# A change to a kernel

A Trainium2 kernel in raw Bass. Each change is traced through the code before it is run; then its result is given, and at the end why.

## The inputs

From the reference program:

~~~python
kernel_name = 'mk_decoder_postln_d4_seqx_r4_11e1e7'
~~~

The reference program's inputs, by name, type and shape:

~~~text
x: float32 [2, 1024, 256]
ctx_1024: float32 [2, 77, 256]
mask_S2_ik0: int32 [77]
mask_BxS2_bf0: bool [2, 77]
mask_Bx1xSxS2_ik1: int32 [2, 1, 1024, 77]
L0_attn_w_i: float32 [256]
L0_attn_w_f: float32 [256]
L0_attn_w_h: float32 [256]
L0_xattn_qkv_w: float32 [768, 256]
L0_xattn_proj_w: float32 [256, 256]
L0_xattn_proj_b: float32 [256]
L0_ffn_W_exp: float32 [256, 1024]
L0_ffn_b_exp: float32 [1024]
L0_ffn_up_weights: float32 [10, 512, 2, 2]
L0_ffn_up_bias: float32 [1024]
L0_ffn_down_weights: float32 [10, 512, 2, 2]
L0_ffn_W_con: float32 [1024, 256]
L0_ffn_b_con: float32 [256]
L0_ffn_down_bias: float32 [256]
L1_attn_Wq: float32 [256, 256]
L1_attn_bq: float32 [256]
L1_attn_Wk: float32 [256, 256]
L1_attn_bk: float32 [256]
L1_attn_Wv: float32 [256, 256]
L1_attn_bv: float32 [256]
L1_attn_Wo: float32 [256, 256]
L1_attn_bo: float32 [256]
L1_xattn_Wq: float32 [256, 256]
L1_xattn_Wk: float32 [256, 256]
L1_xattn_Wv: float32 [256, 256]
L1_xattn_Wo: float32 [256, 256]
L1_ffn_Wr: float32 [256, 8]
L1_ffn_Wg: float32 [8, 256, 512]
L1_ffn_Wu: float32 [8, 256, 512]
L1_ffn_Wd: float32 [8, 512, 256]
L1_ffn_Sg: float32 [256, 512]
L1_ffn_Su: float32 [256, 512]
L1_ffn_Sd: float32 [512, 256]
L2_attn_Wq: float32 [16, 16]
L2_attn_Wk: float32 [16, 16]
L2_attn_Wv: float32 [16, 16]
L2_attn_W_out: float32 [256, 256]
L2_attn_b_out: float32 [256]
L2_xattn_Wq: float32 [256, 64]
L2_xattn_bq: float32 [64]
L2_xattn_Wk: float32 [256, 64]
L2_xattn_bk: float32 [64]
L2_ffn_gate_W: float32 [256, 8]
L2_ffn_W1: float32 [8, 256, 128]
L2_ffn_b1: float32 [8, 128]
L2_ffn_W2: float32 [8, 128, 256]
L2_ffn_b2: float32 [8, 256]
L2_ffn_Ws1: float32 [256, 128]
L2_ffn_bs1: float32 [128]
L2_ffn_Ws2: float32 [128, 256]
L2_ffn_bs2: float32 [256]
L2_ffn_route_scale: float32 []
L3_attn_Wq: float32 [256, 256]
L3_attn_Wk: float32 [256, 256]
L3_attn_Wv: float32 [256, 256]
L3_attn_Wo: float32 [256, 256]
L3_xattn_Wq: float32 [256, 256]
L3_xattn_Wk: float32 [256, 256]
L3_xattn_Wv: float32 [256, 256]
L3_xattn_Wo: float32 [256, 256]
L3_ffn_router_w: float32 [256, 16]
L3_ffn_router_b: float32 [16]
L3_ffn_w1: float32 [16, 256, 512]
L3_ffn_b1: float32 [16, 512]
L3_ffn_w2: float32 [16, 512, 256]
L3_ffn_b2: float32 [16, 256]
~~~

## The kernel

This version passes the check below. Parts that the changes do not touch are left out, as marked.

~~~python
from contextlib import ExitStack
import concourse.bass as bass
from concourse import mybir
F32 = mybir.dt.float32
F32R = mybir.dt.float32r
BF16 = mybir.dt.bfloat16
I32 = mybir.dt.int32
U8 = mybir.dt.uint8
U32 = mybir.dt.uint32
ALU = mybir.AluOpType
ACT = mybir.ActivationFunctionType
AX = mybir.AxisListType
P = 128
D = 256
KT = D // P
NB = 2
S = 1024
T = NB * S
NT = T // P
CH = 512
NCH = T // CH
M = 77
# ... lines 23 to 39 left out
def named(**items):
    return type("Named", (), items)
def sems(nc, names):
    return named(**{n: nc.alloc_semaphore(f"{n}_{tag()}") for n in names.split()})
def sbuf(nc, st, name, shape, dt=F32):
    return st.enter_context(nc.sbuf_tensor(f"{name}_{tag()}", shape, dt))
def sbuf_right(nc, st, name, shape, dt=F32):
    return st.enter_context(nc.sbuf_tensor(f"{name}_{tag()}", shape, dt, side="right"))
def psum(nc, st, name, shape, dt=F32):
    return st.enter_context(nc.psum_tensor(f"{name}_{tag()}", shape, dt))
# ... lines 50 to 53 left out
def constants(nc, env, st, dram):
# ... lines 55 to 59 left out
    def load_x(sp, i):
        k, b = i // NB, i % NB
        sp.dma_start(env.xT[:, k, b * S:(b + 1) * S], dram.xT[k * P:(k + 1) * P, b * S:(b + 1) * S]).then_inc(x_in[i], 16)
# ... lines 63 to 70 left out
    def run(pool):
# ... lines 72 to 110 left out
    return named(load_x=load_x, load_pads=load_pads, pads=pads, run=run, minus=minus, x_in=x_in,
                 ident_shaped=s.ident_shaped, minus_shaped=s.minus_shaped)
def attention_front(nc, env, st, dram, w_count, folded=False):
# ... lines 114 to 116 left out
    first = sbuf_right(nc, st, "first", [P, 2, 2, S], F32R)
# ... lines 118 to 121 left out
    loaded = [n for n in ("bq", "bk") if n in dram]
# ... lines 123 to 125 left out
    def load(sp):
        for i, n in enumerate(("bq", "bk")):
            if n in dram:
                sp.dma_start(bias[:, i, :], dram[n]).then_inc(s.bias_ready, 16)
        if bv is not None:
            sp.dma_start(bv[:, :], dram["bv"].partition_broadcast(P)).then_inc(s.bv_loaded, 16)
# ... lines 132 to 136 left out
    def fold(pe, bank):
# ... lines 138 to 160 left out
    def keep(act, bank, i, stored):
# ... lines 162 to 199 left out
def plain_front(nc, env, st, w_count):
    dense = sbuf_right(nc, st, "dense", [P, 2, S])
    first = sbuf_right(nc, st, "first", [P, 2, S])
# ... lines 203 to 206 left out
    def load(sp):
        pass
# ... lines 209 to 222 left out
    def keep(act, bank, i, stored):
# ... lines 224 to 245 left out
    return named(dense=dense, first=first, s=s, load=staticmethod(load), clear=staticmethod(clear), project=staticmethod(project),
                 keep=staticmethod(keep), lower=None, copy=staticmethod(copy), copy_keys=staticmethod(copy_keys),
                 copy_queries=staticmethod(copy_queries), await_copies=staticmethod(await_copies))
def row_norm(nc, env, products, rows=None, kept=True, ahead=None, masks=None, route=None, front=None):
# ... lines 250 to 254 left out
    with ExitStack() as st:
# ... lines 256 to 267 left out
        if masks:
            ahead, make = masks(st)
# ... lines 270 to 383 left out
        def _(act):
# ... lines 385 to 397 left out
            for q in range(NT // 2):
# ... lines 399 to 403 left out
                if front and q in (3, 4, 5, 7):
                    front.keep(act, front_ps[:, :], (3, 4, 5, 7).index(q), s.stored)
            store(NT - 2)
            store(NT - 1)
def turned(env, y):
    def products(pe, t, out, kept):
        for k in range(KT):
            mm = pe.matmul(out[:, k * P:(k + 1) * P], y(k, t), env.ident[:, :], start=(k == 0), stop=kept,
                           skip_group_check=True)
        return mm
    return products
# ... lines 415 to 426 stand in the diff
    seeds = sbuf(nc, st, "seeds", [P, 2, SUB])
    spots = sbuf(nc, st, "spots", [P, 2, P // SUB])
    spread = sbuf(nc, st, "spread", [P, len(FOLDS), NB8, P])
    up_rows = sbuf(nc, st, "up_rows", [P, NB8, D + 1])
    down_rows = sbuf(nc, st, "down_rows", [P, NB8, D])
# ... lines 432 to 442 stand in the diff
    def steps_done(i):
        return 4 * (i + 1) + i // STEPS + 1
    def load(sp):
        def up_coefs(first, n):
            for i in range(first, first + n):
                if i >= RU:
                    sp.wait_ge(s.u_step, steps_done(i - RU))
                sp.dma_start(coef_u[:, i % RU], dram["coef"][i]).then_inc(u_ready[i % RU], 16)
        def down_coefs(first, n):
            for i in range(first, first + n):
                if i >= RD:
                    sp.wait_ge(s.d_step, steps_done(i - RD))
                sp.dma_start(coef_d[:, i % RD], dram["coef"][2 * STEPS + i]).then_inc(d_ready[i % RD], 16)
        begin.load_x(sp, 0)
        down_coefs(0, 1)
        up_coefs(0, 1)
        begin.load_x(sp, 1)
        down_coefs(1, 1)
# ... lines 461 to 479 stand in the diff
        sp.dma_start(down_rows[:, :, :], dram["fold_down"].rearrange("(f n) d -> n f d", n=P)).then_inc(s.down_back, 16)
        sp.wait_ge(s.up_kept, 2)
        sp.dma_start(dram["fold_up"].rearrange("(f n) d -> n f d", n=P), up_rows[:, :, :]).then_inc(s.up_stored, 16)
# ... lines 483 to 496 stand in the diff
        by_high = env.ident[:, :].rearrange("p (c i) -> p c i", i=P // SUB)
        dve.tensor_reduce(seeds[:, 0, :], by_low.rearrange("p a j -> p j a"), AX.X, ALU.add).then_inc(s.marked, 1)
        dve.tensor_reduce(spots[:, 0, :], by_low, AX.X, ALU.add).then_inc(s.marked, 1)
        dve.tensor_reduce(seeds[:, 1, :], by_high, AX.X, ALU.add).then_inc(s.marked, 1)
        dve.tensor_reduce(spots[:, 1, :], by_high.rearrange("p c i -> p i c"), AX.X, ALU.add).then_inc(s.marked, 1)
        dve.wait_ge(s.marked, 4)
    def chain(eng, n):
        high, down = n in (1, 2), n // 2
        y, tmp = small[:, down], part[:, down]
        step, done = (s.d_step, s.down_spread) if down else (s.u_step, s.up_spread)
        eng.tensor_copy(y, over(seeds[:, int(high), :], NB8)).then_inc(step, 1)
        for t in range(STEPS):
            i = n % 2 * STEPS + t
            stride = 2 ** (STEPS - 1 - t if down else t)
            now = coef_d[:, i % RD] if down else coef_u[:, i % RU]
# ... lines 512 to 514 left out
            if down:
                eng.wait_ge(d_ready[i % RD], 16 * (i // RD + 1))
            else:
                eng.wait_ge(u_ready[i % RU], 16 * (i // RU + 1))
            eng.wait_ge(step, steps_done(i) - 4)
            for x in range(2):
                eng.tensor_tensor(pairs(tmp, x), pairs(y, 1 - x), pairs(par, x), ALU.mult).then_inc(step, 1)
            eng.wait_ge(step, steps_done(i) - 2)
            eng.tensor_tensor(y, y, own, ALU.mult).then_inc(step, 1)
# ... lines 524 to 537 left out
    def run(pool):
# ... lines 539 to 544 left out
    def products(pe):
# ... lines 546 to 551 left out
        pe.wait_ge(s.up_spread, 1)
        for f in range(NB8):
            mm = pe.matmul(B[:, f, :], spread[:, 0, f, :], up_rows[:, f, 0:D], start=True, stop=True)
        mm.then_inc(s.first_up, 1)
# ... lines 556 to 559 left out
        pe.wait_ge(s.down_spread, 2)
        pe.wait_ge(s.down_back, 16)
        pe.wait_ge(s.up_kept, 2)
        for f in range(NB8):
            mm = pe.matmul(A[:, f, :], spread[:, 3, f, :], down_rows[:, f, :], start=(f % 2 == 0), stop=True, skip_group_check=True)
        mm.then_inc(s.second_down, 1)
        pe.wait_ge(s.up_spread, 2)
# ... lines 567 to 572 left out
        pe.wait_ge(begin.minus_shaped, 1)
        pe.wait_ge(s.con_high, 1)
        for f in range(NB8):
            mm = pe.matmul(A[:, f, :], begin.minus[:, :], fold.con_hi[:, f, :].bitcast(F32), start=False, stop=True, skip_group_check=True)
        mm.then_inc(s.con_left, 1)
        pe.wait_ge(s.con_low, 1)
# ... lines 579 to 589 stand in the diff
    def keep_first_up(act):
        act.wait_ge(s.first_up, 1)
        act.wait_ge(s.first_bias, 1)
        act.activation(up_rows[:, :, 0:D], B[:, :, :], ACT.Copy).then_inc(s.up_kept, 1)
        act.activation(up_rows[:, :, D], A[:, 0, 0:NB8], ACT.Copy).then_inc(s.up_kept, 1)
    def keep_down_high(act):
        act.wait_ge(s.second_down, 1)
        act.activation(fold.con_hi[:, :, :], A[:, :, :], ACT.Copy).then_inc(s.con_high, 1)
    def keep_down_low(act):
        act.wait_ge(s.con_left, 1)
        act.activation(fold.con_lo[:, :, :], A[:, :, :], ACT.Copy).then_inc(s.con_low, 1)
    def keep_up_high(act):
        act.wait_ge(s.second_up, 1)
        act.activation(high_w, up_w, ACT.Copy).then_inc(s.w_high, 1)
    def keep_up_low(act):
        act.wait_ge(s.w_left, 1)
        act.activation(low_w, up_w, ACT.Copy).then_inc(s.w_low, 1)
# ... lines 607 to 615 stand in the diff
        h_out = sbuf(nc, st, "h_out", [P, KT, T])
        s = sems(nc, "loaded negated abs_done exp_done ln_done relu_done soft_done diff_done gates_done half_done sig_done "
                         "top_done v_done scanned")
        with ExitStack() as inner:
            mag = sbuf(nc, inner, "mag", [P, 2, 2, S])
            relu = sbuf(nc, inner, "relu", [P, 2, 2, S])
            diff = h_out[:, :, :].rearrange("p k (b s) -> p (k b) s", b=NB)
            gate = sbuf(nc, inner, "gate", [P, 2, 2, S])
# ... lines 624 to 630 stand in the diff
            def _(sp):
                for n in "fih":
                    sp.dma_start(w[n][:, :], dram["w_" + n]).then_inc(s.loaded, 16)
                beside.load(sp)
            @block.gpsimd
            def _(pool):
                begin.run(pool)
                beside.run(pool)
            @block.tensor
            def _(pe):
                beside.products(pe)
            @block.scalar
            def _(act):
                def sides(n):
# ... lines 645 to 647 left out
                    act.wait_ge(begin.x_in[n], 16)
                    if n >= 2:
                        act.wait_ge(s.diff_done, n - 1)
                    for a, g in enumerate("fi"):
                        act.activation(mag[:, z, a, :], x, ACT.Abs, scale=w[g][:, k:k + 1]).then_inc(s.abs_done, 1)
                    for a, g in enumerate("fi"):
                        act.activation(relu[:, z, a, :], x, ACT.Relu, scale=neg[g][:, k:k + 1]).then_inc(s.relu_done, 1)
# ... lines 655 to 660 left out
                def gates(n):
# ... lines 662 to 665 left out
                    act.activation(low[:, z, :], env.xT[:, k, b * S:(b + 1) * S], ACT.Sigmoid, scale=w["h"][:, k:k + 1]).then_inc(s.sig_done, 1)
# ... lines 667 to 670 left out
                    act.activation(gate[:, z, 0, :], diff[:, n, :], ACT.Sigmoid, scale=-1.0).then_inc(s.gates_done, 1)
                act.wait_ge(s.loaded, 48)
# ... lines 673 to 679 left out
                beside.first_down(act)
                sides(2)
                beside.first_up(act)
# ... lines 683 to 688 left out
                beside.down_high(act)
                gates(1)
                beside.down_low(act)
# ... lines 692 to 699 stand in the diff
                dve.wait_ge(s.loaded, 48)
                for g in "fi":
                    dve.tensor_scalar(neg[g][:, :], w[g][:, :], -1.0, None, ALU.mult).then_inc(s.negated, 1)
# ... lines 703 to 709 left out
                def hidden(n):
                    k, b = items[n]
                    dve.wait_ge(begin.x_in[n], 16)
                    dve.tensor_scalar(hid[:, n % 2, :], env.xT[:, k, b * S:(b + 1) * S], w["h"][:, k:k + 1], 0.5, ALU.mult, ALU.add)\
                       .then_inc(s.half_done, 1)
                def scan(n):
# ... lines 716 to 722 left out
                    dve.tensor_tensor(hid[:, z, :], hid[:, z, :], gate[:, z, 1, :], ALU.mult).then_inc(s.v_done, 1)
                    dve.wait_ge(s.v_done, n + 1)
                    dve.wait_ge(s.gates_done, 2 * n + 2)
                    dve.tensor_tensor_scan(h_out[:, k, b * S:(b + 1) * S], gate[:, z, 0, :], hid[:, z, :], 0.0,
                                           ALU.mult, ALU.add).then_inc(s.scanned, 1)
                beside.chain(dve, 2)
                hidden(0)
                hidden(1)
# ... lines 731 to 736 stand in the diff
                for n in range(len(items)):
                    if n >= 2:
# ... lines 739 to 760 stand in the diff
        inv = sbuf(nc, st, "inv", [P, UNITS, QT])
        pr = sbuf(nc, st, "pr", [P, UNITS, QT, M])
# ... lines 763 to 771 stand in the diff
            block = inner.enter_context(nc.Block())
# ... lines 773 to 783 stand in the diff
            @block.tensor
            def _(pe):
                def scores(u):
                    if u >= 2:
                        pe.wait_ge(s.sub_done, u - 1)
                    b = u * QT // HT
                    for t in range(QT):
                        tok = (u * QT + t) * P
                        for k in range(KT):
                            mm = pe.matmul(score_ps[:, u % 2, t, 0:M], env.xT[:, k, tok:tok + P], qkT[:, k, b * M:(b + 1) * M],
                                           start=(k == 0), stop=(k == KT - 1), skip_group_check=True)
                    mm.then_inc(s.score_ready, 1)
                def turn(u):
                    pe.wait_ge(s.exp_done, u + 1)
                    if u >= 2:
                        pe.wait_ge(s.turned_kept, u - 1)
                    for t in range(QT):
                        mm = pe.transpose(turn_ps[0:M, u % 2, t, :], pr[:, u, t, :], env.ident[:, :])
# ... lines 802 to 808 stand in the diff
                        if n >= 2 and i % 2 == 0:
                            pe.wait_ge(s.out_kept, 2 * (n - 1))
# ... lines 811 to 836 stand in the diff
                        scores(u + 2)
                    if u + 1 < UNITS:
                        turn(u + 1)
                    outputs(u)
            @block.scalar
            def _(act):
                def exponent(u):
                    act.wait_ge(s.sub_done, u + 1)
                    act.activation(pr[:, u], sc[:, u % 2], ACT.Exp, scale=scale).then_inc(s.exp_done, 1)
                def keep_outputs(u):
                    act.wait_ge(s.inv_done, u + 1)
                    for t in range(QT):
# ... lines 849 to 851 left out
                        act.activation(o[:, i, :], out_ps[:, n % 2, i % 2, :], ACT.Copy, scale=inv[:, u, t:t + 1]).then_inc(s.out_kept, 1)
# ... lines 853 to 859 left out
            def _(dve):
                def soften(u):
                    dve.wait_ge(s.score_ready, u + 1)
                    dve.tensor_reduce(rowmax[:, u, :], score_ps[:, u % 2, :, 0:M], AX.X, ALU.max).then_inc(s.max_done, 1)
                    dve.wait_ge(s.max_done, u + 1)
                    if u >= 2:
                        dve.wait_ge(s.exp_done, u - 1)
                    dve.tensor_tensor(sc[:, u % 2], score_ps[:, u % 2, :, 0:M], last(rowmax[:, u, :], M), ALU.subtract)                       .then_inc(s.sub_done, 1)
                def weigh(u):
                    dve.wait_ge(s.exp_done, u + 1)
                    dve.tensor_reduce(rowsum[:, u, :], pr[:, u], AX.X, ALU.add).then_inc(s.sum_done, 1)
                    dve.wait_ge(s.sum_done, u + 1)
                    dve.reciprocal(inv[:, u, :], rowsum[:, u, :]).then_inc(s.inv_done, 1)
# ... lines 873 to 890 stand in the diff
                        soften(u + 2)
                    if u + 1 < UNITS:
                        weigh(u + 1)
# ... lines 894 to 897 left out
        def proj(pe, t, out, kept):
# ... lines 899 to 903 left out
        row_norm(nc, env, proj, rows=rows, kept=False)
def butterfly_ffn(nc, env, dram, fold, ahead, front):
    NF = FF // P
    with ExitStack() as st:
        x_hi, x_lo = (room[:, :, :, :].rearrange("p a b s -> p (a b s)").rearrange("p (k t) -> p k t", k=KT) for room in (front.parts, front.first))
# ... lines 909 to 1014 left out
def stacked_attention(nc, env, dram, kind, scale, w_count, front, ahead=None):
# ... lines 1016 to 1031 left out
    wq, wk, wv = env.w3[:, 0], env.w3[:, 1], env.w3[:, 2]
# ... lines 1033 to 1085 left out
    with ExitStack() as st:
# ... lines 1087 to 1089 left out
        with ExitStack() as inner:
# ... lines 1091 to 1250 left out
            def _(pe):
# ... lines 1252 to 1287 left out
                def group(step, p, c):
                    pack = steps[step % nS] if step is not None else []
                    chunk = chunks[c % nC] if c is not None else []
                    if pack:
                        g = step // nS
                        if step:
                            pe.wait_ge(s.exp_done, 2 * (step - 1) + p + 1)
                        if p == 0 and opens[step % nS]:
                            pe.wait_ge(c_loaded[half_of[step % nS]], 32 * (g + 1))
                    if chunk:
                        gm = c // nC
                        if p == 0 and c in (0, TH):
                            front.await_copies(pe, c // TH)
                        elif p == 0 and c % nC == 0:
                            pe.wait_ge(*stacks_done(gm))
                        t, k0, k1, _ = chunk[0]
                    for side in range(2 if pack else 0):
                        j, lo, hi, _ = pack[0]
                        rows = slice(64 * side, 64 * (side + 1))
                        mm = pe.matmul(st_ps[:, p, side, 0:hi - lo], stack_of(1, g)[rows, p, j * P:(j + 1) * P], stack_of(0, g)[rows, p, lo:hi],
                                       start=True, stop=True, skip_group_check=True)
                        if side:
                            mm.then_inc(s.s_ready, 1)
                    for side in range(2 if chunk else 0):
                        key = ("piece", c, 2 * (1 - p) + side)
                        room(key)
                        rows = slice(64 * side, 64 * side + HP)
                        pe.matmul(spot(key)[:, 0:k1 - k0], stack_of(0, gm)[rows, 1 - p, t * P:(t + 1) * P],
                                  stack_of(1, gm)[rows, 1 - p, k0:k1], start=True, stop=True, skip_group_check=True).then_inc(s.dve_filled, 1)
# ... lines 1317 to 1378 left out
            def _(act):
                def keep(what, k, x):
# ... lines 1381 to 1400 left out
                def keep_values(k, x):
                    key = ("values", k, x)
                    act.wait_ge(s.act_filled, filled(key))
                    if k >= 2:
                        act.wait_ge(s.av_done, 2 * nS * (k - 1))
                    act.activation(v[:, k % 2, 2 * x:2 * x + 2, :, 0:HD], spot(key)[:, 0:D].rearrange("p (i h d) -> p i h d", i=2, h=H // 2),
                                   ACT.Copy).then_inc(s.act_freed, 1)
# ... lines 1408 to 1436 left out
            def _(dve):
                def pieces(c, heads):
                    g, i = divmod(c, nC)
                    for a in heads:
# ... lines 1441 to 1445 left out
                        if kind == "causal" and k1 == (t + 1) * P:
                            dve.tensor_tensor_reduce(out=masked[:, a, 0:k1 - k0], in0=spot(key)[:, 0:k1 - k0], in1=env.causal_wide[:, CH - (k1 - k0):],
                                                     scale=1.0, scalar=-3e38, op0=ALU.add, op1=ALU.max,
# ... lines 1449 to 1452 left out
                def keep_values(k, x):
                    key = ("values", k, x)
                    m = units[2 * k][1] // 2
                    dve.wait_ge(s.dve_filled, filled(key))
                    if k >= 2:
                        dve.wait_ge(s.av_done, 2 * nS * (k - 1))
                    dve.tensor_tensor(v[:, k % 2, 2 * x:2 * x + 2, :, 0:HD], spot(key)[:, 0:D].rearrange("p (i h d) -> p i h d", i=2, h=H // 2),
                                      over(bv[:, m * P:(m + 1) * P], 2).rearrange("p i (h d) -> p i h d", h=H // 2), ALU.add)\
                       .then_inc(s.dve_freed, 1)
# ... lines 1462 to 1479 left out
                def turned(step):
                    hc = step // nS * HALVES + half_of[step % nS]
                    dve.wait_ge(s.av_done, step + 1)
                    if hc:
                        dve.wait_ge(s.divided, hc)
                    dve.transpose(byq[:, :], acc[:, :]).then_inc(s.turned, 1)
                    dve.wait_ge(s.turned, hc + 1)
                    dve.reciprocal(inv[:, :], byq[:, :].rearrange("p (n r) -> p n r", r=2 * HD)[:, :, HD]).then_inc(s.inverted, 1)
# ... lines 1488 to 1517 left out
        row_norm(nc, env, project, ahead=ahead)
def self_attention(nc, env, dram, kind, scale, w_count, front, ahead=None, masks=None):
# ... lines 1520 to 1532 left out
    wq, wk, wv = env.w3[:, 0], env.w3[:, 1], env.w3[:, 2]
# ... lines 1534 to 1584 left out
    with ExitStack() as st:
# ... lines 1586 to 1588 left out
        with ExitStack() as inner:
# ... lines 1590 to 1693 left out
            def _(pe):
# ... lines 1695 to 1716 left out
                def group(step, p, c):
# ... lines 1718 to 1820 left out
            def _(act):
                def keep(what, k, x):
# ... lines 1823 to 1833 left out
                def keep_values(b, x):
                    key = ("values", b, x)
                    act.wait_ge(s.act_filled, filled(key))
                    act.activation(v[:, b, x, :, 0:HD], spot(key)[:, 0:D].rearrange("p (h d) -> p h d", h=H), ACT.Copy)\
                       .then_inc(s.act_freed, 1)
# ... lines 1839 to 1861 left out
            def _(dve):
# ... lines 1863 to 1900 left out
                def keep_values(b, x):
                    key = ("values", b, x)
                    dve.wait_ge(s.dve_filled, filled(key))
                    dve.tensor_tensor(v[:, b, x, :, 0:HD], spot(key)[:, 0:D].rearrange("p (h d) -> p h d", h=H),
                                      bv[:, :].rearrange("p (h d) -> p h d", h=H), ALU.add).then_inc(s.dve_freed, 1)
# ... lines 1906 to 1923 left out
                def turned(step):
                    hc = step // nS * HALVES + half_of[step % nS]
                    dve.wait_ge(s.av_done, step + 1)
                    if hc:
                        dve.wait_ge(s.divided, hc)
                    dve.transpose(byq[:, :], acc[:, :]).then_inc(s.turned, 1)
                    dve.wait_ge(s.turned, hc + 1)
                    dve.reciprocal(inv[:, :], byq[:, :].rearrange("p (n r) -> p n r", r=2 * HD)[:, :, HD]).then_inc(s.inverted, 1)
# ... lines 1932 to 1960 left out
        row_norm(nc, env, project, ahead=ahead, masks=masks)
def cross_attention(nc, env, dram, kind, hd, scale, weights, w_count, mask=None, ahead=None, route=None, split=None, early=None):
    G = HD // hd
# ... lines 1964 to 1973 left out
    WQ = NX // 2 * DR
    W = NX * P
    flat = weights
    wq = flat[:, 0:KT * WQ].rearrange("p (k n) -> p k n", k=KT)
    wk = flat[:, KT * WQ:KT * (WQ + W)].rearrange("p (k n) -> p k n", k=KT)
# ... lines 1979 to 1985 left out
    with ExitStack() as st:
        wo = sbuf(nc, st, "wo", [P, KT, D]) if G == 1 else None
        o = sbuf(nc, st, "o", [P, KT, T])
        with ExitStack() as inner:
# ... lines 1990 to 2047 left out
            def _(pe):
                def keys(u):
                    for k in range(KT):
                        mm = pe.matmul(st_ps[:, u, 0:NB * M], wk[:, k, u * P:(u + 1) * P], env.ctxT[:, k, :],
                                       start=(k == 0), stop=(k == KT - 1))
                    mm.then_inc(s.k_ready, 1)
                def values():
                    for b in range(NB):
                        for k in range(KT):
                            rows = env.ctxT[:, k, b * M:(b + 1) * M]
                            if G == 1:
                                mm = pe.matmul(max_ps[0:M, 0, b * D:(b + 1) * D], rows, wv[:, k, :], start=(b == 0 and k == 0),
                                               stop=(k == KT - 1), skip_group_check=True)
                            else:
                                mm = pe.matmul(max_ps[0:M, 0, b * D + k * P:b * D + (k + 1) * P], rows, env.ident[:, :],
                                               start=(b == 0 and k == 0), stop=True, skip_group_check=True)
                    mm.then_inc(s.v_ready, 1)
# ... lines 2065 to 2160 left out
            def _(act):
                def keep(n, h):
# ... lines 2163 to 2170 left out
                def keys(u):
                    act.wait_ge(s.k_ready, u + 1)
                    act.activation(kT[:, u].rearrange("p b m -> p (b m)"), st_ps[:, u, 0:NB * M], ACT.Identity, bias=bk[:, u:u + 1])\
                       .then_inc(s.k_kept, 1)
# ... lines 2175 to 2200 left out
            def _(dve):
# ... lines 2202 to 2212 left out
                def evacuate(g, h, gg):
                    b, u = units[g]
                    n = (g * HALVES + h) * G + gg
                    half, group = (gg, u) if G == 2 else (u % 2, u // 2)
# ... lines 2217 to 2265 left out
def expert_split(nc, st, dram, NG, per, F):
# ... lines 2267 to 2269 left out
    def opened(inner):
        raw = sbuf(nc, inner, "raw", [P, NG, NWE])
        s = sems(nc, "loaded0 loaded1 loaded2 hi_done lo_done")
        loaded = (s.loaded0, s.loaded1, s.loaded2)
        def load(sp):
            for e in range(NG):
                up = raw[:, e, 0:KT * per * F].rearrange("p (k f) -> p k f", k=KT)
                sp.dma_start(up, dram["W1"][e].rearrange("(k p) f -> p k f", p=P)).then_inc(loaded[e], 16)
                down = raw[:, e, KT * per * F:].rearrange("p (f n) -> p f n", n=D)
                sp.dma_start(down, dram["W2"][e].rearrange("(f p) n -> p f n", p=P)).then_inc(loaded[e], 16)
        def keep(act, e):
# ... lines 2281 to 2285 left out
        return named(load=staticmethod(load), keep=staticmethod(keep), lower=staticmethod(lower))
    return named(hi=hi, lo=lo, NG=NG, per=per, F=F, opened=staticmethod(opened))
def dense_moe(nc, env, dram, E, topk, split, ahead, opening):
# ... lines 2289 to 2294 left out
    with ExitStack() as st:
        y = sbuf(nc, st, "y", [P, KT, T])
        y_bias = sbuf(nc, st, "y_bias", [P, KT])
        with ExitStack() as inner:
# ... lines 2299 to 2337 left out
            def _(sp):
# ... lines 2339 to 2347 left out
                for q in range(TURNS // HV):
                    c, e = divmod(q, NG)
                    first = 0 if q else 1
# ... lines 2351 to 2404 left out
            def _(act):
                def keep(j):
# ... lines 2407 to 2486 left out
def routed_moe(nc, env, dram, E, K, F, glu, shared, out=None, ahead=None, front=None, early=None):
# ... lines 2488 to 2502 left out
    RU = 8 if glu else 6
# ... lines 2504 to 2511 left out
    with ExitStack() as st:
# ... lines 2513 to 2529 left out
        begin = sbuf(nc, st, "begin", [P, E])
# ... lines 2531 to 2578 left out
        A = psum(nc, st, "A", [P, 4, CH])
# ... lines 2580 to 2607 left out
        def down_rows(j):
# ... lines 2609 to 2817 left out
        def _(act_e):
# ... lines 2819 to 2832 left out
            def keep(u):
# ... lines 2834 to 2845 left out
            for j in range(NBLK):
# ... lines 2847 to 2855 left out
                else:
# ... lines 2857 to 2864 left out
                    if j < 2:
                        act_e.wait_ge(s.gT_ready, j + 1)
                        for a in range(2):
                            at = j * (T // 2) + a * CH
                            kept = act_e.activation(gT[:, at:at + CH], A[0:E, 1 + 2 * a, :], ACT.Copy)
# ... lines 2870 to 3060 left out
def decoder(nc, d, out, stages=STAGES):
    def group(prefix):
        return {n[len(prefix):]: a for n, a in d.items() if n.startswith(prefix)}
    def space(prefix):
        return named(**group(prefix))
    with ExitStack() as st:
        env = named(
            w_ready=nc.alloc_semaphore("w_ready"), wide=sbuf(nc, st, "wide", [P, d["L1x_W"].shape[1]]), pad_dram=d["pad_mask"],
# ... lines 3069 to 3076 left out
        env.causal_qk = env.causal_wide[:, CH - P:]
        env.w3 = env.wide[:, 0:3 * KT * D].rearrange("p (a k n) -> p a k n", a=3, k=KT)
        env.fold = env.w3[:, 0, 1, 0:P]
        env.logits = env.wide[:, 3 * KT * D:3 * KT * D + NT * 16]
        def weights_of(prefix):
            def load(sp):
                for i, n in enumerate(("Wq", "Wk", "Wv")):
                    sp.dma_start(env.w3[:, i], d[prefix + n].rearrange("(k p) n -> p k n", p=P)).then_inc(env.w_ready, 16)
            return load
        def shared_weights(prefix):
            def load(sp):
                for i, n in enumerate(("Wq", "Wk", "Wv")):
                    sp.dma_start(env.w3[:, i, 0, 0:P], d[prefix + n]).then_inc(env.w_ready, 16)
            return load
        def layer0_and_first_attentions():
            right = ExitStack()
            with ExitStack() as ws:
# ... lines 3094 to 3106 stand in the diff
        def cross_weights(prefix, to):
            def load(sp):
                sp.dma_start(to, d[prefix + "W"]).then_inc(env.w_ready, 16)
            return load
        def first_attentions(front, right):
            stacked_attention(nc, env, group("L1a_"), "causal", float(HD ** -0.5), 48, front, ahead=cross_weights("L1x_", env.wide[:, :]))
            right.close()
        def first_routed(right):
            with ExitStack() as ws:
                w = sbuf(nc, ws, "w", [P, 4, d["L1f_S"].shape[1]])
                shared_loaded = nc.alloc_semaphore("shared_loaded")
                def load(sp):
                    sp.dma_start(w[:, 3, :], d["L1f_S"]).then_inc(shared_loaded, 16)
                cross_attention(nc, env, group("L1x_"), "xcausal", HD, float(HD ** -0.5), env.wide[:, :], 64,
                                route=named(Wr=d["L1f_Wr"], E=8, b=None), early=load)
                front = attention_front(nc, env, right, group("L2a_"), 112, folded=True)
                with nc.cleanup_on_exit():
                    routed_moe(nc, env, group("L1f_"), 8, 2, 512, True, True, ahead=shared_weights("L2a_"), front=front, early=named(w=w, loaded=shared_loaded))
            return front
        def routed_and_middle_attentions():
# ... lines 3127 to 3130 left out
            mask = named(qk=staticmethod(lambda b, t: env.pad_qk[:, b, :]), kq=staticmethod(lambda b: env.pad_kq[:, b, :]))
# ... lines 3132 to 3139 left out
        def last_attentions(front, right):
            with ExitStack() as ms:
# ... lines 3142 to 3144 left out
                def masks(st):
# ... lines 3146 to 3148 left out
                    def load(sp):
                        cross_weights("L3x_", wx[:, :])(sp)
                        for b in range(NB):
                            sp.dma_start(raw_qk[:, b], d["mask_qk"][b].rearrange("(t p) m -> p t m", p=P)).then_inc(s.qk_loaded, 16)
                        for b in range(NB):
                            sp.dma_start(raw_kq[:, b, :], d["mask_kq"][b]).then_inc(s.kq_loaded, 16)
# ... lines 3155 to 3162 left out
                mask = named(qk=staticmethod(lambda b, t: seen_qk[:, b, t, :]), kq=staticmethod(lambda b, lo, hi: seen_kq[:, b, lo:hi]))
# ... lines 3164 to 3173 left out
def layouts(i):
# ... lines 3175 to 3231 left out
    for p, q in (("L1x_", "L1_xattn_"), ("L3x_", "L3_xattn_")):
        wq, wk, wv = (a[q + n].T for n in ("Wq", "Wk", "Wv"))
# ... lines 3234 to 3282 left out
~~~

## The check

Each version is built for the chip and then run in the instruction-level simulator with its race detector on. The run must end, and the outputs must be finite and agree with the reference within bounds. A version can fail by a data race, a semaphore race, a deadlock, NaN or inf, wrong values, a read of memory that it has not written, or a refusal by the build. The simulator fills memory that was never written with NaN and refuses most reads of bytes that still belong to an earlier tile. The race detector takes semaphore waits and drains, with what follows from them, as order. Queue order serves between TensorE's matmuls and transposes, except in the row-tile case below; on another engine it does not order a compute instruction's write after an earlier compute instruction's read, whatever the distance. It also counts as data races, when nothing orders them, two engines on one PSUM bank and 32-partition quadrant, reads included; two matmuls from different row tiles of one tiling mode into one bank and quadrant; and two Pool instructions in which different Q7 cores both read or both write the same 16 partitions, the cores being counted from each operand's start partition. A wait on an engine's compute instruction covers its earlier compute instructions. Most reads of SBUF or PSUM bytes last written under another tensor's name are refused, padding included.

## Change 1, to the kernel above

~~~diff
--- before.py
+++ after.py
@@ -415,12 +415,12 @@
 FF = 1024
 NS = 10
 FOLDS = ("up_low", "up_high", "down_high", "down_low")
-def folding(nc, env, st, dram, fold, begin):
+def folding(nc, env, st, dram, fold, begin, wide):
     SUB = 32
     NB8 = FF // P
     STEPS = 5
     coef_u = env.w3[:, :, :, :].rearrange("p i o (f j) -> p i o f j", j=SUB)
-    RU, RD = 3, 6
+    RU, RD = 3, 4
     coef_d = sbuf(nc, st, "coef_d", [P, RD, 2, NB8, SUB])
     small = sbuf(nc, st, "small", [P, 2, NB8, SUB])
     part = sbuf(nc, st, "part", [P, 2, NB8, SUB])
@@ -432,11 +432,11 @@
     ups = sbuf(nc, st, "ups", [P, 3, NB8])
     A = psum(nc, st, "A", [P, NB8, D])
     B = psum(nc, st, "B", [P, NB8, D])
-    s = sems(nc, "coef_u0 coef_u1 coef_u2 coef_d0 coef_d1 coef_d2 coef_d3 coef_d4 coef_d5 u_step d_step up_loaded down_loaded up_bias_loaded marked up_spread down_spread "
+    s = sems(nc, "coef_u0 coef_u1 coef_u2 coef_d0 coef_d1 coef_d2 coef_d3 u_step d_step up_loaded down_loaded up_bias_loaded marked up_spread down_spread "
                  "first_up first_bias second_up second_bias first_down second_down up_kept bias_kept bias_done down_kept "
                  "up_stored up_back bias_stored bias_back down_stored down_back con_high con_low con_left w_high w_low w_left x_loaded")
     u_ready = (s.coef_u0, s.coef_u1, s.coef_u2)
-    d_ready = (s.coef_d0, s.coef_d1, s.coef_d2, s.coef_d3, s.coef_d4, s.coef_d5)
+    d_ready = (s.coef_d0, s.coef_d1, s.coef_d2, s.coef_d3)
     up_w = B[:, :, :].rearrange("p (k a) (b n) -> p k (a b) n", k=KT, b=2)
     high_w = fold.up_hi[:, :, :].rearrange("p k (n r) -> p k r n", r=NB8)
     low_w = fold.up_lo[:, :, :].rearrange("p k (n r) -> p k r n", r=NB8)
@@ -461,19 +461,20 @@
         up_coefs(1, 1)
         down_coefs(2, 2)
         up_coefs(2, 1)
+        sp.dma_start(down_rows[:, :, :], dram["W_con"]).then_inc(s.down_loaded, 16)
+        begin.load_x(sp, 2)
         down_coefs(4, 1)
-        sp.dma_start(down_rows[:, :, :], dram["W_con"]).then_inc(s.down_loaded, 16)
         up_coefs(3, 1)
-        begin.load_x(sp, 2)
         begin.load_x(sp, 3)
         up_coefs(4, 1)
         sp.dma_start(up_rows[:, :, :], dram["W_expT"]).then_inc(s.up_loaded, 16)
         sp.dma_start(ups[:, 0, :], dram["up_bias"]).then_inc(s.up_bias_loaded, 16)
         up_coefs(5, 1)
-        down_coefs(5, 5)
+        down_coefs(5, 4)
         up_coefs(6, 2)
         sp.wait_ge(s.down_kept, 1)
         sp.dma_start(dram["fold_down"].rearrange("(p r) d -> p r d", p=P), down_rows[:, :, :]).then_inc(s.down_stored, 16)
+        down_coefs(9, 1)
         up_coefs(8, 1)
         begin.load_pads(sp)
         sp.wait_ge(s.down_stored, 16)
@@ -483,14 +484,15 @@
         up_coefs(9, 1)
         sp.wait_ge(s.up_stored, 16)
         sp.dma_start(up_rows[:, :, :], dram["fold_up"].rearrange("(p r) d -> p r d", p=P)).then_inc(s.up_back, 16)
+        sp.wait_ge(s.up_spread, 2)
+        wide.load(sp)
         sp.dma_start(env.x[:, :, :], dram["x"].rearrange("(t p) d -> p t d", p=P)).then_inc(s.x_loaded, 16)
-        sp.dma_start(env.ctxT[:, :, :], dram["ctxT"].rearrange("(k p) t -> p k t", p=P)).then_inc(s.x_loaded, 16)
         sp.wait_ge(s.bias_done, 1)
         sp.dma_start(dram["fold_bias"].rearrange("(p r) -> p r", p=P), ups[:, 1, :]).then_inc(s.bias_stored, 16)
         sp.wait_ge(s.bias_stored, 16)
         sp.dma_start(fold.up_b[:, :], dram["fold_bias"].rearrange("(f n) -> n f", n=P), allow_slow_non_contiguous=True).then_inc(s.bias_back, 16)
         sp.wait_ge(s.bias_back, 16)
-        sp.wait_ge(s.x_loaded, 32)
+        sp.wait_ge(s.x_loaded, 16)
     def marks(dve):
         dve.wait_ge(begin.ident_shaped, 1)
         by_low = env.ident[:, :].rearrange("p (a j) -> p a j", j=SUB)
@@ -579,11 +581,15 @@
         for r in range(NB8):
             mm = pe.matmul(A[:, 0, r:r + 1], spread[:, 1, r, :], up_rows[:, r, D:D + 1], start=True, stop=True)
         mm.then_inc(s.second_bias, 1)
+        pe.wait_ge(s.bias_kept, 1)
+        wide.keys(pe, A)
         pe.wait_ge(s.w_high, 1)
         for k in range(KT):
             for r in range(NB8):
                 mm = pe.matmul(up_w[:, k, r, :], begin.minus[:, :], high_w[:, k, r, :].bitcast(F32), start=False, stop=True, skip_group_check=True)
         mm.then_inc(s.w_left, 1)
+        wide.queries(pe, A)
+        wide.values(pe, A)
     def keep_first_down(act):
         act.wait_ge(s.first_down, 1)
         act.activation(down_rows[:, :, :], A[:, :, :], ACT.Copy).then_inc(s.down_kept, 1)
@@ -607,9 +613,9 @@
     def keep_second_bias(act):
         act.wait_ge(s.second_bias, 1)
         act.activation(ups[:, 2, :], A[:, 0, 0:NB8], ACT.Copy).then_inc(s.bias_kept, 1)
-    return named(load=load, marks=marks, chain=chain, run=run, products=products, first_up=keep_first_up, first_down=keep_first_down,
+    return named(A=A, load=load, marks=marks, chain=chain, run=run, products=products, first_up=keep_first_up, first_down=keep_first_down,
                  down_high=keep_down_high, down_low=keep_down_low, up_high=keep_up_high, up_low=keep_up_low, second_bias=keep_second_bias)
-def min_gru(nc, env, dram, weights, fold, ahead, first):
+def min_gru(nc, env, dram, weights, fold, wide, first):
     with ExitStack() as st:
         w = {n: sbuf(nc, st, f"w_{n}", [P, KT]) for n in "fih"}
         neg = {n: sbuf(nc, st, f"neg_{n}", [P, KT]) for n in "fi"}
@@ -624,7 +630,7 @@
             low = sbuf(nc, inner, "low", [P, 2, S])
             hid = sbuf(nc, inner, "hid", [P, 2, S])
             begin = constants(nc, env, inner, first)
-            beside = folding(nc, env, inner, weights, fold, begin)
+            beside = folding(nc, env, inner, weights, fold, begin, wide)
             block = inner.enter_context(nc.Block())
             items = [(k, b) for k in range(KT) for b in range(NB)]
             @block.sync
@@ -692,8 +698,11 @@
                 gates(2)
                 beside.up_high(act)
                 beside.second_bias(act)
+                wide.keep_keys(act, beside.A)
                 gates(3)
                 beside.up_low(act)
+                wide.keep_queries(act, beside.A)
+                wide.keep_values(act, beside.A)
             @block.vector
             def _(dve):
                 beside.marks(dve)
@@ -731,6 +740,7 @@
                 soften(0)
                 soften(1)
                 begin.pads(dve)
+                wide.mark(dve)
                 beside.chain(dve, 3)
                 soften(2)
                 soften(3)
@@ -739,22 +749,66 @@
                         dve.wait_ge(s.scanned, n - 1)
                         hidden(n)
                     scan(n)
-        row_norm(nc, env, turned(env, lambda k, t: h_out[:, k, t * P:(t + 1) * P]), ahead=ahead)
-def wide_cross(nc, env, dram, loaded):
+        row_norm(nc, env, turned(env, lambda k, t: h_out[:, k, t * P:(t + 1) * P]))
+def wide_keys(nc, env, st, dram, ctxT):
+    NK = NB * M
+    wkT, wq, wvT = env.w3[:, 0], env.w3[:, 1], env.w3[:, 2]
+    mask_i = sbuf(nc, st, "mask_i", [M, 1], I32)
+    keep = sbuf(nc, st, "keep", [M, 1])
+    keyT = sbuf(nc, st, "keyT", [P, KT, NK])
+    qkT = sbuf(nc, st, "qkT", [P, KT, NK])
+    v = sbuf(nc, st, "v", [M, NB, D])
+    s = sems(nc, "loaded mask_loaded kept key_ready key_kept qk_ready qk_kept v_ready")
+    def load(sp):
+        sp.dma_start(mask_i[:, :], dram["mask"].rearrange("(m a) -> m a", a=1)).then_inc(s.mask_loaded, 16)
+        for i, n in enumerate(("wkT", "wq", "wvT")):
+            sp.dma_start(env.w3[:, i], dram[n].rearrange("(k p) n -> p k n", p=P)).then_inc(s.loaded, 16)
+        sp.dma_start(env.ctxT[:, :, :], ctxT.rearrange("(k p) t -> p k t", p=P)).then_inc(s.loaded, 16)
+    def mark(dve):
+        dve.wait_ge(s.mask_loaded, 16)
+        dve.tensor_scalar(keep[:, :], mask_i[:, :], 0, None, ALU.not_equal).then_inc(s.kept, 1)
+    def keys(pe, A):
+        pe.wait_ge(s.loaded, 64)
+        for m in range(KT):
+            for k in range(KT):
+                mm = pe.matmul(A[:, 2 * m, 0:NK], wkT[:, k, m * P:(m + 1) * P], env.ctxT[:, k, :], start=(k == 0), stop=(k == KT - 1))
+        mm.then_inc(s.key_ready, 1)
+    def keep_keys(act, A):
+        act.wait_ge(s.key_ready, 1)
+        for m in range(KT):
+            kept = act.activation(keyT[:, m, :], A[:, 2 * m, 0:NK], ACT.Copy)
+        kept.then_inc(s.key_kept, 1)
+    def queries(pe, A):
+        pe.wait_ge(s.key_kept, 1)
+        for m in range(KT):
+            for k in range(KT):
+                mm = pe.matmul(A[:, 4 + 2 * m, 0:NK], wq[:, k, m * P:(m + 1) * P], keyT[:, k, :], start=(k == 0), stop=(k == KT - 1))
+        mm.then_inc(s.qk_ready, 1)
+    def keep_queries(act, A):
+        act.wait_ge(s.qk_ready, 1)
+        for m in range(KT):
+            act.activation(qkT[:, m, :], A[:, 4 + 2 * m, 0:NK], ACT.Copy)
+    def values(pe, A):
+        for b in range(NB):
+            for k in range(KT):
+                mm = pe.matmul(A[0:M, 2 * b, :], env.ctxT[:, k, b * M:(b + 1) * M], wvT[:, k, :], start=(k == 0), stop=(k == KT - 1))
+        mm.then_inc(s.v_ready, 1)
+    def keep_values(act, A):
+        act.wait_ge(s.v_ready, 1)
+        act.wait_ge(s.kept, 1)
+        for b in range(NB):
+            act.activation(v[:, b, :], A[0:M, 2 * b, :], ACT.Copy, scale=keep[:, 0:1])
+    return named(load=load, mark=mark, keys=keys, keep_keys=keep_keys, queries=queries, keep_queries=keep_queries, values=values,
+                 keep_values=keep_values, qkT=qkT, v=v)
+def wide_cross(nc, env, dram, wide):
     scale = float(32 ** -0.5)
-    NK = NB * M
     HT = NT // NB
     QT = HT // 2
     UNITS = NT // QT
-    wkT, wq, wvT = env.w3[:, 0], env.w3[:, 1], env.w3[:, 2]
+    qkT, v = wide.qkT, wide.v
     with ExitStack() as st:
         projT = sbuf(nc, st, "projT", [P, KT, D])
         proj_b = sbuf(nc, st, "proj_b", [P, KT])
-        mask_i = sbuf(nc, st, "mask_i", [M, 1], I32)
-        keep = sbuf(nc, st, "keep", [M, 1])
-        keyT = sbuf(nc, st, "keyT", [P, KT, NK])
-        qkT = sbuf(nc, st, "qkT", [P, KT, NK])
-        v = sbuf(nc, st, "v", [M, NB, D])
         sc = sbuf(nc, st, "sc", [P, 2, QT, M])
         rowmax = sbuf(nc, st, "rowmax", [P, UNITS, QT])
         rowsum = sbuf(nc, st, "rowsum", [P, UNITS, QT])
@@ -763,9 +817,8 @@
         prT = sbuf(nc, st, "prT", [M, UNITS, QT, P])
         o = sbuf(nc, st, "o", [P, NT, D])
         with ExitStack() as inner:
-            s = sems(nc, "proj_loaded kept key_ready key_kept qk_ready qk_kept v_ready v_kept score_ready max_done sub_done "
+            s = sems(nc, "proj_loaded score_ready max_done sub_done "
                          "exp_done sum_done inv_done turned turned_kept out_ready out_kept moved")
-            small_ps = psum(nc, inner, "small_ps", [P, 2, CH])
             score_ps = psum(nc, inner, "score_ps", [P, 2, QT, P])
             turn_ps = psum(nc, inner, "turn_ps", [P, 2, QT, P])
             out_ps = psum(nc, inner, "out_ps", [P, 2, 2, D])
@@ -773,11 +826,10 @@
             @block.sync
             def _(sp):
                 sp.dma_start(proj_b[:, :], dram.proj_b).then_inc(s.proj_loaded, 16)
-                sp.dma_start(mask_i[:, :], dram.mask.rearrange("(m a) -> m a", a=1)).then_inc(s.proj_loaded, 16)
                 sp.dma_start(projT[:, :, :], dram.projT.rearrange("(k p) n -> p k n", p=P)).then_inc(s.proj_loaded, 16)
             @block.gpsimd
             def _(pool):
-                pool.wait_ge(s.proj_loaded, 48)
+                pool.wait_ge(s.proj_loaded, 32)
                 pool.wait_ge(s.score_ready, UNITS)
                 for k in range(KT):
                     pool.tensor_scalar(env.xT[:, k, :], env.xT[:, k, :], proj_b[:, k:k + 1], None, ALU.add).then_inc(s.moved, 1)
@@ -802,7 +854,6 @@
                     mm.then_inc(s.turned, 1)
                 def outputs(u):
                     pe.wait_ge(s.turned_kept, u + 1)
-                    pe.wait_ge(s.v_kept, 1)
                     for t in range(QT):
                         i = u * QT + t
                         n = i // 2
@@ -811,26 +862,8 @@
                         mm = pe.matmul(out_ps[:, n % 2, i % 2, :], prT[:, u, t, :], v[:, u * QT // HT, :], start=True, stop=True, skip_group_check=True)
                         if i % 2:
                             mm.then_inc(s.out_ready, 1)
-                pe.wait_ge(loaded, 48)
-                for m in range(KT):
-                    for k in range(KT):
-                        mm = pe.matmul(small_ps[:, m, 0:NK], wkT[:, k, m * P:(m + 1) * P], env.ctxT[:, k, :],
-                                       start=(k == 0), stop=(k == KT - 1))
-                mm.then_inc(s.key_ready, 1)
-                pe.wait_ge(s.key_kept, 1)
-                for m in range(KT):
-                    for k in range(KT):
-                        mm = pe.matmul(small_ps[:, m, 0:NK], wq[:, k, m * P:(m + 1) * P], keyT[:, k, :],
-                                       start=(k == 0), stop=(k == KT - 1))
-                mm.then_inc(s.qk_ready, 1)
-                pe.wait_ge(s.qk_kept, 1)
                 scores(0)
                 scores(1)
-                for b in range(NB):
-                    for k in range(KT):
-                        mm = pe.matmul(small_ps[0:M, b, 0:D], env.ctxT[:, k, b * M:(b + 1) * M], wvT[:, k, :],
-                                       start=(k == 0), stop=(k == KT - 1))
-                mm.then_inc(s.v_ready, 1)
                 turn(0)
                 for u in range(UNITS):
                     if u + 2 < UNITS:
@@ -873,18 +906,9 @@
                 def keep_turned(u):
                     dve.wait_ge(s.turned, u + 1)
                     dve.tensor_copy(prT[:, u].rearrange("m t p -> m (t p)"), turn_ps[0:M, u % 2].rearrange("m t p -> m (t p)"))                       .then_inc(s.turned_kept, 1)
-                dve.wait_ge(s.key_ready, 1)
-                dve.tensor_copy(keyT[:, :, :], small_ps[:, :, 0:NK]).then_inc(s.key_kept, 1)
-                dve.wait_ge(s.qk_ready, 1)
-                dve.tensor_copy(qkT[:, :, :], small_ps[:, :, 0:NK]).then_inc(s.qk_kept, 1)
-                dve.wait_ge(s.proj_loaded, 48)
-                dve.tensor_scalar(keep[:, :], mask_i[:, :], 0, None, ALU.not_equal).then_inc(s.kept, 1)
                 soften(0)
                 soften(1)
                 weigh(0)
-                dve.wait_ge(s.v_ready, 1)
-                dve.wait_ge(s.kept, 1)
-                dve.tensor_scalar(v[:, :, :], small_ps[0:M, :, 0:D], keep[:, 0:1], None, ALU.mult).then_inc(s.v_kept, 1)
                 keep_turned(0)
                 for u in range(UNITS):
                     if u + 2 < UNITS:
@@ -3094,13 +3118,10 @@
                 fold = named(up_hi=sbuf(nc, ws, "up_hi", [P, KT, FF], F32R), up_lo=sbuf(nc, ws, "up_lo", [P, KT, FF], F32R),
                              con_hi=sbuf(nc, ws, "con_hi", [P, FF // P, D], F32R), con_lo=sbuf(nc, ws, "con_lo", [P, FF // P, D], F32R),
                              up_b=sbuf(nc, ws, "up_b", [P, FF // P]))
-                with nc.cleanup_on_exit():
-                    wide_loaded = nc.alloc_semaphore("wide_loaded")
-                    def wide_weights(sp):
-                        for i, n in enumerate(("wkT", "wq", "wvT")):
-                            sp.dma_start(env.w3[:, i], d["L0x_" + n].rearrange("(k p) n -> p k n", p=P)).then_inc(wide_loaded, 16)
-                    min_gru(nc, env, group("L0a_"), dict(group("L0f_"), x=d["in_x"], ctxT=d["in_ctxT"]), fold, wide_weights, space("in_"))
-                    wide_cross(nc, env, space("L0x_"), wide_loaded)
+                with nc.cleanup_on_exit(), ExitStack() as wk:
+                    wide = wide_keys(nc, env, wk, group("L0x_"), d["in_ctxT"])
+                    min_gru(nc, env, group("L0a_"), dict(group("L0f_"), x=d["in_x"]), fold, wide, space("in_"))
+                    wide_cross(nc, env, space("L0x_"), wide)
                 front = attention_front(nc, env, right, group("L1a_"), 48)
                 butterfly_ffn(nc, env, space("L0f_"), fold, weights_of("L1a_"), front)
             first_attentions(front, right)
~~~

### Trace

1. The diff, hunk by hunk.
- `folding` gains `wide`; `RD` goes 6 to 4, so `coef_d` has four slots.
- Semaphores `coef_d4` and `coef_d5` go; `d_ready` has four entries.
- SP list: the `W_con` load and `load_x(sp, 2)` move ahead of `down_coefs(4, 1)`; `down_coefs(5, 5)` becomes `down_coefs(5, 4)`, and `down_coefs(9, 1)` comes after the `fold_down` store.
- SP list, later: `sp.wait_ge(s.up_spread, 2)` then `wide.load(sp)`; the `ctxT` load leaves `x_loaded` (32 to 16).
- PE list: `wide.keys`, `wide.queries`, `wide.values` into `A`.
- `folding` returns `A`; `min_gru` takes `wide`.
- ACT list: `keep_keys`, `keep_queries`, `keep_values`.
- DVE list: `wide.mark(dve)` between `begin.pads(dve)` and `beside.chain(dve, 3)`.
- New `wide_keys` holds `mask_i`, `keep`, `keyT`, `qkT`, `v` and eight semaphores; `wide_cross` loses that work, `small_ps` and a third of `proj_loaded`.
- The caller opens `wk` around both functions.

2. The slots of `coef_d`. Chain `n` uses `i = n % 2 * STEPS + t`, so chain 2 (down) takes i = 0..4 and chain 3 takes i = 5..9. `down_coefs` waits `s.d_step` for `steps_done(i - RD)` when `i >= RD`. With `steps_done(i) = 4*(i+1) + i//5 + 1`: steps_done(0) = 5, (1) = 9, (2) = 13, (3) = 17, (4) = 21, (5) = 26. With RD = 4, i = 4 waits for 5, i = 5 for 9, i = 6 for 13, i = 7 for 17, i = 8 for 21 and i = 9 for 26. Before the change, i = 9 waited on steps_done(3) = 17.

3. Semaphores of the slots. Slot i % 4 is awaited at `16 * (i // RD + 1)`: i = 9 is slot 1, value 48, after i = 1 and i = 5 gave 32. Each reuse waits for the step that consumed the old contents, and that step waited for the older load. No ambiguity among the increments is visible.

4. Who supplies `d_step` = 26? Chain 2's opening copy gives 1 and each step gives 4, as `steps_done` counts (the last add of a step is in left-out lines, but `steps_done(i) - 4` and `- 2` agree with it). After chain 2, `d_step` is 21. The copy opening chain 3 gives 22, and step i = 5 brings it to 26. So `down_coefs(9, 1)` passes on SP only after DVE has run the first step of `beside.chain(dve, 3)`.

5. What stands before chain 3 on DVE? The printed order is `soften(0)`, `soften(1)`, `begin.pads(dve)`, `wide.mark(dve)`, `beside.chain(dve, 3)`. The new `mark` opens with `dve.wait_ge(s.mask_loaded, 16)`. DVE's instructions are one in-order stream, so chain 3 cannot begin until that wait passes.

6. Who increments `mask_loaded`? Only `wide.load`: `sp.dma_start(mask_i[:, :], ...).then_inc(s.mask_loaded, 16)`. Its place on SP: `down_coefs(9, 1)`, `up_coefs(8, 1)`, `begin.load_pads(sp)`, `sp.wait_ge(s.down_stored, 16)`, the folded loads and stores, `up_coefs(9, 1)`, `sp.wait_ge(s.up_stored, 16)`, `sp.wait_ge(s.up_spread, 2)`, then `wide.load(sp)`. SP also runs in order, so the mask load is issued only after `down_coefs(9, 1)` has passed its wait for 26.

7. The cycle: SP at `d_step >= 26` needs chain 3; DVE at `mask_loaded >= 16` needs SP past that point. Could another engine move `d_step`? It is incremented in `chain` for n of 2 or 3 (`step, done = (s.d_step, s.down_spread) if down`), and both those calls are printed on DVE. The body of `run(pool)` is left out, but two up chains are what remains for it, and those move `u_step`. Does SP reach the point at all? Its earlier waits are met by chain 2, the up chains and `down_kept`, so it does and stays there.

8. The same knot shows in `begin.load_pads(sp)`, which now sits behind `down_coefs(9, 1)` while `begin.pads(dve)` sits before chain 3. What `pads` waits on is left out; if it waits on the pad load, DVE stops one call earlier. The stop does not depend on it, since step 6 rests on printed lines.

9. The remaining places. `env.w3` is shared by `coef_u` and the wide weights; `sp.wait_ge(s.up_spread, 2)` is after both up chains, and `loaded` at 64 takes all four of its DMAs, so no partial count is trusted there.

10. PSUM in `A`: [P, 8, 256] fp32 is 8 KiB, four banks. Keys go to indices 0 and 2 (banks 0 and 1) after `bias_kept`, which covers ACT's earlier reads of `A`. Queries go to indices 4 and 6 (banks 2 and 3) after `key_kept`; values go back to banks 0 and 1 after that same wait. ACT reading banks 2 and 3 for `qkT` meets PE writing banks 0 and 1: disjoint. The `minus` matmuls with `start=False` are in `B`, so the new `start` flags do not clear their bits.

11. ACT and PE among themselves: `bias_kept` precedes `keep_keys` on ACT, `w_high` comes from the earlier `up_high`, and `w_left` is issued before `queries`. That closes, but `keep_values` waits on `s.kept`, which comes from the stuck `mark`. `qkT` and `v` carry no completion semaphore to `wide_cross`; the block's end and `row_norm` stand between, with unseen lines, and it is not reached.

12. Weighing. The SP and DVE waits form a closed cycle on every schedule, with values 26 against a maximum of 21, so no timing escapes it. No data race seen precedes it. The forecast is a run that stops with SP in `down_coefs(9, 1)` and DVE in `wide.mark`, or in `begin.pads` just before.

Verdict before the run: it deadlocks (chance of passing: 3 in 100).

### Result

The version deadlocked.

~~~text
DeadlockException: Deadlock detected!
simulate(): machine quiescent with 15 timeline(s) still parked — deadlock:
  Core 0: DVE waits for SP, SP waits for DVE.
  Core 0: DVE is stuck at I-530 (TensorScalarPtr, kernel.py:69): pad_loaded_72 (Sem132) is 0 and must be >= 64. SP I-95 (DMACopy, kernel.py:65) would add 16, but comes 2 instructions after I-92, where SP is stuck; 3 mor
~~~

## Trying a fix

Step 8 found it: DVE is in `begin.pads`, where `pad_loaded_72` is 0 of 64, because SP stands in `down_coefs(9, 1)`, two instructions ahead of the pad load. Step 7's knot with `wide.mark` lies behind it. Both orders need mending; the cut message shows only the first.

~~~diff
--- before.py
+++ after.py
@@ -475,7 +475,7 @@
         sp.wait_ge(s.down_kept, 1)
         sp.dma_start(dram["fold_down"].rearrange("(p r) d -> p r d", p=P), down_rows[:, :, :]).then_inc(s.down_stored, 16)
-        down_coefs(9, 1)
         up_coefs(8, 1)
         begin.load_pads(sp)
+        down_coefs(9, 1)
         sp.wait_ge(s.down_stored, 16)
         sp.dma_start(down_rows[:, :, :], dram["fold_down"].rearrange("(f n) d -> n f d", n=P)).then_inc(s.down_back, 16)
@@ -741,8 +741,8 @@
                 soften(1)
                 begin.pads(dve)
-                wide.mark(dve)
                 beside.chain(dve, 3)
                 soften(2)
                 soften(3)
+                wide.mark(dve)
                 for n in range(len(items)):
                     if n >= 2:
~~~

The pad load now precedes the wait for 26, so DVE can enter chain 3 and free the slot. The mask wait follows chain 3, while `keep_values` comes last on ACT, so neither cycle remains. No buffer or count changes. The risks are left-out waits in `run` or `soften`, and a fault in the hand-over of `qkT` and `v` that the deadlock hid. Passing is likely. Chance of passing: 80 in 100.

The patched version passed the check.

The pass confirms that with the two moves together neither wait of DVE on SP closes a cycle; both waits are still there, and neither move was run alone, and the patched version was not run on a chip. It cures the fault with the rest of the change kept, `RD` at 4 included. The last down load now queues behind `up_coefs(8, 1)` and the pad load, and `wide.mark(dve)` behind `soften(3)`, later than the cycle requires. The forecast rightly left the waits in the left-out lines open.

## Why change 1 failed

Two engines that each issue in order deadlock when each stands at a wait that only a later instruction of the other can meet. This follows from the code's waits and the Trainium skill: the PSUM page calls VectorE's queue strict FIFO, and the hang guide lists unsatisfiable semaphore waits as a cause. Six slots had protected this order, since chain 2 alone met every down load's wait. A chip would likely hang too (not run).

The trace in hindsight. Steps 4 to 6 decided it and hold: load 9 needs chain 3's first step. Step 10 is too broad in saying that the `minus` matmuls with `start=False` are in `B`: those that end in `con_left` write `A`, but they come before `wide.keys` on PE, so the verdict does not change. The run stopped in `pads`, the doubt that step 8 left open because its body was not printed. The `mark` knot of step 6 is real on the printed lines and was never reached; the patched version removes it by placing `wide.mark(dve)` after chain 3. Step 7 guessed that the left-out `run(pool)` moves `u_step` and not `d_step`; the message's SP waiting for DVE fits that.

To carry over. When a ring of load buffers shrinks, or a load or a wait is added or moved around it, recompute which consumer step each later load waits for, then check that nothing queued behind that load feeds, directly or through another engine, an instruction standing before that step on the consumer's engine.
